# A change to a kernel

A Trainium2 kernel in Tile for eight cores. Each change is traced through the code before it is run; then its result is given, and at the end why.

## The inputs

From the reference program:

~~~python
kernel_name = 'mk_xattn_seq_d2_seqx_r4_44d6f7'
~~~

The reference program's inputs, by name, type and shape, before any split over the cores:

~~~text
x: bfloat16 [2, 512, 320]
ctx_768: bfloat16 [2, 1024, 192]
L0_xattn_Wq: bfloat16 [320, 320]
L0_xattn_Wk: bfloat16 [192, 320]
L0_xattn_Wv: bfloat16 [192, 320]
L0_xattn_Wq_ca: bfloat16 [4, 320]
L0_xattn_Wk_ca: bfloat16 [192, 320]
L0_xattn_Wv_ca: bfloat16 [192, 320]
L0_xattn_Wout: bfloat16 [320, 320]
L0_xattn_b_out: bfloat16 [320]
L1_xattn_n1_g: bfloat16 [320]
L1_xattn_n1_b: bfloat16 [320]
L1_xattn_q1: bfloat16 [320, 320]
L1_xattn_k1: bfloat16 [320, 320]
L1_xattn_v1: bfloat16 [320, 320]
L1_xattn_o1_w: bfloat16 [320, 320]
L1_xattn_o1_b: bfloat16 [320]
L1_xattn_n2_g: bfloat16 [320]
L1_xattn_n2_b: bfloat16 [320]
L1_xattn_q2: bfloat16 [320, 320]
L1_xattn_k2: bfloat16 [192, 320]
L1_xattn_v2: bfloat16 [192, 320]
L1_xattn_o2_w: bfloat16 [320, 320]
L1_xattn_o2_b: bfloat16 [320]
L1_xattn_n3_g: bfloat16 [320]
L1_xattn_n3_b: bfloat16 [320]
L1_xattn_ff_w1: bfloat16 [320, 2560]
L1_xattn_ff_b1: bfloat16 [2560]
L1_xattn_ff_w2: bfloat16 [1280, 320]
L1_xattn_ff_b2: bfloat16 [320]
~~~

## The kernel

This version passes the check below.

~~~python
import numpy as np
import ml_dtypes
from concourse import bass, mybir
from concourse.kernels.custom_comms.operand import DstId, remote_transfer
from concourse.libnrt import (
    PhysicalAddress,
    get_dma_mask_from_physical,
    logical_to_physical_core_id,
)
BF = mybir.dt.bfloat16
F32 = mybir.dt.float32
ACT = mybir.ActivationFunctionType
ALU = mybir.AluOpType
POOL = mybir.EngineType.Pool
EPS = 1e-5
CW = 51
def input_shard_spec():
    return {}
def _phys(node4):
    return [logical_to_physical_core_id(lg, node4, trn_type="TRN2") for lg in range(128)]
def _bf(a):
    return np.ascontiguousarray(np.asarray(a, np.float32).astype(ml_dtypes.bfloat16))
def _ap(base, *dims):
    return bass.AP(base.tensor, base.offset, [base.ap[0], *[list(d) for d in dims]])
def kernel(tc, ins, outs):
    nc = tc.nc
    out = outs[0]
    V, A, PE, G, SP = nc.vector, nc.scalar, nc.tensor, nc.gpsimd, nc.sync
    I = {k: v for k, v in ins.items()}
    W0 = lambda n: I["L0_xattn_" + n]
    W1 = lambda n: I["L1_xattn_" + n]
    idx = np.linspace(0, 191, 512).astype(np.int64)
    gat = np.zeros((4, CW, 128), np.float32)
    for q in range(4):
        for r in range(128):
            gat[q, idx[128 * q + r] - 47 * q, r] = 1.0
    msk = np.zeros((128, 4), np.float32)
    for p in range(128):
        msk[p, (p // 16) % 4] = 1.0
    c_gat = nc.inline_tensor(_bf(gat.reshape(4 * CW, 128)), "c_gat")
    c_id = nc.inline_tensor(_bf(np.eye(128)), "c_id")
    msk2 = np.zeros((128, 30), np.float32)
    msk2[:, 0:4] = msk
    for p in range(80):
        msk2[p, 4 + p // 40] = 1.0
    for p in range(128):
        for c in range(3):
            if c * 128 + p < 320:
                msk2[p, 6 + c * 8 + (c * 128 + p) // 40] = 1.0
    c_msk = nc.inline_tensor(_bf(msk2), "c_msk")
    pid = SP.partition_id()
    batch = pid // 4
    quad = pid % 4
    from contextlib import ExitStack
    with ExitStack() as st:
        wp = st.enter_context(tc.sbuf_pool(name="wp", bufs=1))
        kp = st.enter_context(tc.sbuf_pool(name="kp", bufs=2))
        pp = st.enter_context(tc.sbuf_pool(name="pp", bufs=4))
        psS = st.enter_context(tc.psum_pool(name="psS", bufs=2))
        psO = st.enter_context(tc.psum_pool(name="psO", bufs=2))
        psM = st.enter_context(tc.psum_pool(name="psM", bufs=2))
        def wt(name, shape, dt=BF):
            return wp.tile(shape, dt, name=name)
        xf = I["x"][:].flatten_outer_dims()
        cf = I["ctx_768"][:].flatten_outer_dims()
        zer = wt("zer", [128, 512])
        G.memset(zer[:], 0.0)
        warm = wt("warm", [1, 2])
        V.memset(warm[:], 0.0)
        A.activation(warm[:, 1:2], warm[:, 0:1], ACT.Exp)
        ident = wt("ident", [128, 128])
        A.dma_start(out=ident[:], in_=c_id[:, :])
        apid = A.partition_id()
        aquad = apid % 4
        xb = wt("xb", [128, 4, 320])
        for i in range(2):
            SP.dma_start(out=xb[:, 2 * i : 2 * i + 2, :],
                         in_=xf[bass.ds(batch * 512 + 256 * i, 256), :].rearrange("(c p) d -> p c d", p=128))
        ctx = wt("ctx", [128, 8, 192])
        SP.dma_start(out=ctx[:], in_=cf[bass.ds(batch * 1024, 1024), :].rearrange("(p c) d -> p c d", p=128))
        cat = wt("cat", [4, CW])
        SP.dma_start(out=cat[:], in_=cf[bass.ds(batch * 1024 + 1020, 4), bass.ds(quad * 47, CW)])
        wqca = wt("wqca", [4, 8, 64])
        V.memset(wqca[:], 0.0)
        A.dma_start(out=wqca[:, :, 0:40], in_=W0("Wq_ca")[:].rearrange("p (h d) -> p h d", h=8))
        maskb = wt("maskb", [128, 30])
        A.dma_start(out=maskb[:], in_=c_msk[:, :])
        mask = wt("mask", [128, 30], F32)
        G.tensor_copy(out=mask[:], in_=maskb[:])
        def slc(name, src, p, k):
            t = wt(name, [p, k, 80])
            A.dma_start(out=t[:], in_=src[:, bass.ds(aquad * 80, 80)].rearrange("(c p) n -> p c n", p=p))
            return t
        wks = slc("wks", W0("Wk"), 96, 2)
        wqs = wt("wqs", [128, 4, 80])
        for i in range(2):
            A.dma_start(out=wqs[64 * i : 64 * i + 40], in_=W0("Wq")[:, bass.ds(aquad * 80, 80)].rearrange(
                "(t i d) n -> i d t n", t=4, i=2)[i])
        wvs = slc("wvs", W0("Wv"), 96, 2)
        wkp = wt("wkp", [96, 2, 2, 64])
        wqp = wt("wqp", [128, 4, 2, 64])
        V.memset(wkp[:], 0.0)
        V.memset(wqp[:], 0.0)
        def ld192(eng, name, src, pad=0):
            t = wt(name, [96, 2, 320 + pad])
            eng.dma_start(out=t[:, :, 0:320], in_=src[:].rearrange("(c p) n -> p c n", p=96))
            return t
        def ld320(eng, name, src, n=320, pad=0):
            t = wt(name, [128, 3, n + pad])
            eng.dma_start(out=t[:, 0:2, 0:n], in_=src[0:256, :].rearrange("(c p) n -> p c n", p=128))
            eng.dma_start(out=t[0:64, 2, 0:n], in_=src[256:320, :])
            return t
        def ldrow(eng, name, src, n=320):
            t = wt(name, [64, n])
            eng.dma_start(out=t[:], in_=src[:].unsqueeze(0).to_broadcast([64, n]))
            return t
        wq = ld320(SP, "wq", W0("Wq"))
        wkca = ld192(SP, "wkca", W0("Wk_ca"))
        wvca = ld192(SP, "wvca", W0("Wv_ca"))
        wout = ld320(SP, "wout", W0("Wout"))
        gt = wt("gt", [CW, 128])
        SP.dma_start(out=gt[:], in_=c_gat[bass.ds(quad * CW, CW), :])
        b_out = ldrow(SP, "b_out", W0("b_out"))
        xr = wt("xr", [64, 2, 320])
        SP.dma_start(out=xr[:], in_=xf[bass.ds(pid * 128, 128), :].rearrange("(h p) d -> p h d", p=64))
        ctxo = wt("ctxo", [128, 2, 192])
        SP.dma_start(out=ctxo[:], in_=cf[bass.ds(batch * 1024 + quad * 256, 256), :].rearrange("(p c) d -> p c d", p=128))
        k2 = ld192(SP, "k2", W1("k2"), 64)
        v2 = ld192(SP, "v2", W1("v2"))
        lnv = wt("lnv", [6, 320])
        for i, n in enumerate(("n1_g", "n1_b", "n2_g", "n2_b", "n3_g", "n3_b")):
            SP.dma_start(out=lnv[i : i + 1, :], in_=W1(n)[:].unsqueeze(0))
        k1 = ld320(SP, "k1", W1("k1"), pad=64)
        v1 = ld320(SP, "v1", W1("v1"))
        q1 = ld320(SP, "q1", W1("q1"), pad=64)
        o1 = ld320(SP, "o1", W1("o1_w"))
        o1b = ldrow(SP, "o1b", W1("o1_b"))
        q2 = ld320(SP, "q2", W1("q2"), pad=64)
        o2 = ld320(SP, "o2", W1("o2_w"))
        o2b = ldrow(SP, "o2b", W1("o2_b"))
        w1 = wt("w1", [128, 3, 2560])
        w2 = wt("w2", [128, 10, 320])
        def load_ff(after):
            V.tensor_copy(out=w1[0:1, 0:2, 0:1], in_=after)
            V.tensor_copy(out=w2[0:1, 0:2, 0:1], in_=after)
            SP.dma_start(out=w1[:, 0:2, :], in_=W1("ff_w1")[0:256, :].rearrange("(c p) n -> p c n", p=128))
            SP.dma_start(out=w1[0:64, 2, :], in_=W1("ff_w1")[256:320, :])
            SP.dma_start(out=w1[64:65, 2, :], in_=W1("ff_b1")[:].unsqueeze(0))
            SP.dma_start(out=w2[:], in_=W1("ff_w2")[:].rearrange("(c p) n -> p c n", p=128))
        fb2 = ldrow(SP, "fb2", W1("ff_b2"))
        def dup_tail(w):
            kn = w.shape[1]
            if kn == 2:
                G.tensor_copy(out=w[:, :, 320:384], in_=w[:, :, 256:320])
            else:
                G.tensor_copy(out=w[:, 0:2, 320:384], in_=w[:, 0:2, 256:320])
                G.tensor_copy(out=w[0:64, 2, 320:384], in_=w[0:64, 2, 256:320])
        ones = wt("ones", [1, 64])
        G.memset(ones[:], 1.0)
        rall = wt("rall", [128, 64], F32)
        G.memset(rall[:], 1.0)
        nhalf = wt("nhalf", [64, 1], F32)
        G.memset(nhalf[:], -0.5)
        v0a = wt("v0a", [128, 8, 2, 41])
        G.memset(v0a[:, :, :, 40:41], 1.0)
        v2o = wt("v2o", [128, 2, 10, 33])
        G.memset(v2o[:, :, :, 32:33], 1.0)
        k2o = wt("k2o", [128, 3, 256])
        xa = wt("xa", [128, 4, 8, 64])
        V.memset(xa[:, :, :, 41:64], 0.0)
        V.memset(xa[:, :, :, 40:41], 1.0)
        vs = [wt("vs%d" % h, [64, 10, 33]) for h in range(2)]
        ks = [wt("ks%d" % h, [128, 64, 3]) for h in range(2)]
        hT = [[[wt("hT%d_%d_%d" % (s, h, c), [128, 64]) for c in range(3)] for h in range(2)] for s in range(3)]
        for h in range(2):
            G.memset(vs[h][:, :, 32:33], 1.0)
            G.memset(hT[2][h][2][64:65, :], 1.0)
        ypay = [wt("ypay%d" % h, [64, 324]) for h in range(2)]
        for h in range(2):
            G.memset(ypay[h][:, 320:324], 0.0)
        kall = [wt("kall%d" % h, [128, 4, 192]) for h in range(2)]
        vall = [wt("vall%d" % h, [128, 2, 330]) for h in range(2)]
        orv = [wt("orv%d" % h, [64, 4, 80]) for h in range(2)]
        k2r = wt("k2r", [128, 4, 768])
        v2r = wt("v2r", [128, 4, 660])
        ybuf = wt("ybuf", [128, 8, 324])
        G.memset(ybuf[:], 0.0)
        cc = st.enter_context(
            tc.collective(
                replica_groups=[list(range(8))],
                shared_outs=[t[:] for t in (*kall, *vall, *orv, k2r, v2r, ybuf)],
                sems=8,
            )
        )
        same = _phys(0) == _phys(1)
        narm = 128 if same else 512
        def peers(arm, dests, per):
            ph = _phys(arm.node_id_4 & 1)
            lg = arm.logical % 128
            base = lg - lg % 8
            me = ph[lg]
            taken, res = 0, []
            for d in dests:
                pd = ph[base + d]
                free = get_dma_mask_from_physical(me, pd) & ~taken
                es = [e for e in range(16) if free >> e & 1][:per]
                assert len(es) == per
                m = sum(1 << e for e in es)
                taken |= m
                res.append((DstId(rid=arm.pa.rid, pnc=PhysicalAddress.from_phys(pd).pnc), m))
            return res
        passed = cc.remote_sem_update_broadcast(cc.sems[4]).ins
        def flat(t):
            return t.rearrange("p a b -> p (a b)") if len(t.shape) == 3 else t
        def send_group(sem, per, build, acquire):
            for arm in tc.SwitchCoreId([POOL], n=narm):
                r = arm.logical % 8
                tr = []
                lo = r - r % 4
                for d, (dst, m) in enumerate(peers(arm, range(lo, lo + 4), 4)):
                    es = [e for e in range(16) if m >> e & 1]
                    pieces = build(r % 4, d)
                    n = 4 // len(pieces)
                    for i, (src, to) in enumerate(pieces):
                        mk = sum(1 << e for e in es[n * i : n * i + n])
                        tr.append(remote_transfer(dst_ids=[dst], dma_engine_mask=mk, remote_sem=cc.sems[sem].sem,
                                                  src=src, dst=to))
                cc.remote_dma_fused(tr)
            cc.wait_inc(cc.sems[sem], 16, acquire=acquire)
        def send_kv(h):
            def build(r, d):
                hb = 64 * (r % 2)
                return [(flat(ks[h][:]), kall[h][:, r, :]), (flat(vs[h][:]), vall[h][hb : hb + 64, r // 2, :])]
            send_group(h, 2, build, [kall[h][:], vall[h][:]])
        def send_o(h):
            def build(r, d):
                return [(on0[h][64 * (d % 2) : 64 * (d % 2) + 64, d // 2, :], orv[h][:, r, :])]
            send_group(5 + h, 4, build, [orv[h][:]])
        def send_k2():
            def build(r, d):
                return [(flat(k2o[:]), k2r[:, r, :]), (v2o[:].rearrange("p c t d -> p (c t d)"), v2r[:, r, :])]
            send_group(7, 2, build, [k2r[:], v2r[:]])
        def send_y(h):
            for arm in tc.SwitchCoreId([POOL], n=narm):
                r = arm.logical % 8
                [(dst, m)] = peers(arm, [0], 8)
                cc.remote_dma_fused([
                    remote_transfer(dst_ids=[dst], dma_engine_mask=m, remote_sem=cc.sems[2 + h].sem,
                                    src=ypay[h][:], dst=ybuf[64 * h : 64 * h + 64, r, :])
                ])
                if r == 0:
                    cc.wait_inc(cc.sems[2 + h], 64, acquire=[ybuf[:]])
        def M(shape, dt=F32, name="M"):
            return psM.tile(shape, dt, name="M")
        def dup(base, n, step=160, cnt=64):
            return _ap(base, (step, 2), (1, cnt))
        def mm(o, l, r, start, stop, **kw):
            return PE.matmul(o, lhsT=l, rhs=r, start=start, stop=stop, **kw)
        bank = [None]
        def keep(n=1, w=180):
            for _ in range(n):
                mm(bank[0][:, 330 : 330 + w], zer[:, 0:128], zer[:, 0:w], False, False, skip_group_check=True)
        def newO(n=1):
            O = psO.tile([128, 512], F32, name="O")
            for _ in range(n):
                mm(O[:, :], zer[:, 0:128], zer[:], True, False, skip_group_check=True)
            bank[0] = O
            return O
        nl = [0]
        def rcp(src, p):
            n = int(np.prod(src.shape[1:]))
            r = rall[0:p, nl[0] : nl[0] + n]
            nl[0] += n
            if len(src.shape) == 3:
                r = r.rearrange("p (a b) -> p a b", a=src.shape[1])
            V.reciprocal(out=r, in_=src)
            return r
        KC = ((0, 128), (1, 128), (2, 64))
        pe = tc.manual_schedule(engines={mybir.EngineType.PE})
        st.enter_context(pe)
        class Pipe:
            def __init__(self):
                self.q = []
            def push(self, scores, outputs):
                P = scores()
                self.q.append(lambda: outputs(P))
                if len(self.q) > 2:
                    self.q.pop(0)()
            def flush(self):
                while self.q:
                    self.q.pop(0)()
        pipe = Pipe()
        Oca = newO(9)
        xbT = wt("xbT", [128, 4, 512])
        for c in range(4):
            o, i = xa[:, c, :, 0:40], xb[:, c].rearrange("p (h d) -> p h d", h=8)
            V.tensor_copy(out=o, in_=i)
        for t in range(4):
            ps = M([128, 512], BF)
            for c in range(4):
                PE.transpose(ps[:, c * 128 : (c + 1) * 128], xa[:, c, 2 * t : 2 * t + 2, :].rearrange("p h d -> p (h d)"), ident[:])
            if t % 2 == 0:
                A.copy(out=xbT[:, t, :], in_=ps[:])
            else:
                V.tensor_copy(out=xbT[:, t, :], in_=ps[:])
                for _ in range(2):
                    mm(Oca[:, :], zer[:, 0:128], zer[:], True, False, skip_group_check=True)
        ps = M([128, 4, CW])
        for t in range(4):
            mm(ps[:, t, :], wqca[:, 2 * t : 2 * t + 2, :].rearrange("p h d -> p (h d)"), cat[:], True, True)
        qc = wt("qc", [128, 4, CW])
        V.tensor_copy(out=qc[:], in_=ps[:])
        V.tensor_copy(out=wkp[:, :, :, 0:40], in_=wks[:].rearrange("p c (h d) -> p c h d", h=2))
        for i in range(2):
            V.tensor_copy(out=wqp[64 * i : 64 * i + 40, :, :, 0:40],
                          in_=wqs[64 * i : 64 * i + 40].rearrange("p c (h d) -> p c h d", h=2))
        ctxT = wt("ctxT", [96, 2, 1024])
        def ctx_tr(hf):
            for k in range(2):
                ps = M([96, 512], BF)
                for c in range(4):
                    PE.transpose(ps[:, c * 128 : (c + 1) * 128], ctx[:, hf * 4 + c, 96 * k : 96 * k + 96], ident[:])
                if k == 0 or hf:
                    V.tensor_copy(out=ctxT[:, k, hf * 512 : hf * 512 + 512], in_=ps[:])
                else:
                    A.copy(out=ctxT[:, k, hf * 512 : hf * 512 + 512], in_=ps[:])
        ctx_tr(0)
        q0T = wt("q0T", [128, 512])
        ps = M([128, 512])
        for t in range(4):
            mm(ps[:], wqp[:, t].rearrange("p h d -> p (h d)"), xbT[:, t, :], t == 0, t == 3)
        A.copy(out=q0T[:], in_=ps[:])
        k0T = wt("k0T", [128, 1024])
        def k0proj(hf):
            ps = M([128, 512])
            for k in range(2):
                mm(ps[:], wkp[:, k].rearrange("p h d -> p (h d)"), ctxT[:, k, hf * 512 : hf * 512 + 512], k == 0, k == 1)
            V.tensor_copy(out=k0T[:, hf * 512 : hf * 512 + 512], in_=ps[:])
        def v0proj(hf):
            ps = M([128, 4, 80])
            for c in range(4):
                for k in range(2):
                    mm(ps[:, c, :], ctxT[:, k, (hf * 4 + c) * 128 : (hf * 4 + c + 1) * 128], wvs[:, k, :], k == 0, k == 1)
            V.tensor_copy(out=v0a[:, 4 * hf : 4 * hf + 4, :, 0:40], in_=ps[:].rearrange("p c (h d) -> p c h d", h=2))
        S40 = 40.0**-0.5
        Ocav = Oca[0:CW, 0:328].rearrange("p (h d) -> p h d", h=8)
        def ca_scores(g):
            S = psS.tile([128, 2, 512], F32, name="S")
            for c in range(2):
                for t in range(4):
                    for i in range(2):
                        o = (c * 4 + t) * CW
                        r = slice(64 * i, 64 * i + 64)
                        mm(S[:, i, o : o + CW], xbT[r, t, (2 * g + c) * 128 : (2 * g + c + 1) * 128], qc[r, t, :], True, True)
            P = pp.tile([128, 2, 8 * CW], BF, name="Pc")
            A.activation(P[:], S[:, :, 0 : 8 * CW], ACT.Exp, scale=S40)
            return P
        def ca_out(g, P):
            for c in range(2):
                for hd in range(8):
                    o = (c * 4 + hd // 2) * CW
                    mm(Ocav[:, hd, :], P[:, hd % 2, o : o + CW], xa[:, 2 * g + c, hd, 0:41],
                       False, g == 1 and c == 1, skip_group_check=True)
        def norm_ca(O, name):
            rc = rcp(O[:, :, 40], CW)
            hs = wt(name, [CW, 320])
            V.tensor_tensor(out=hs[:].rearrange("p (h d) -> p h d", h=8), in0=O[:, :, 0:40],
                            in1=rc.unsqueeze(2).to_broadcast([CW, 8, 40]), op=ALU.mult)
            return hs
        Pc0 = ca_scores(0)
        k0proj(0)
        ctx_tr(1)
        Pc1 = ca_scores(1)
        O0 = [None, None]
        on0 = [wt("on0_%d" % h, [128, 2, 80]) for h in range(2)]
        q0v = q0T[:].rearrange("p (r h q) -> p r h q", r=4, h=2)
        def l0_scores(h, g):
            S = psS.tile([128, 2, 512], F32, name="S")
            for c in range(2):
                for hd in range(2):
                    mm(S[:, hd, c * 256 : (c + 1) * 256], k0T[64 * hd : 64 * hd + 64, (2 * g + c) * 128 : (2 * g + c + 1) * 128],
                       q0v[64 * hd : 64 * hd + 64, :, h, :], True, True)
            P = pp.tile([128, 2, 512], BF, name="P")
            A.activation(P[:], S[:], ACT.Exp, scale=S40)
            return P
        def l0_out(h, g, P):
            if O0[h] is None:
                Oh = newO()
                O0[h] = Oh[:, 0:164].rearrange("p (a b d) -> p a b d", a=2, b=2)
            n = 128 if g < 2 else 127
            for c in range(2):
                for b in range(2):
                    for hd in range(2):
                        mm(O0[h][:, b, hd, :], P[0:n, hd, c * 256 + b * 128 : c * 256 + b * 128 + 128], v0a[0:n, 2 * g + c, hd, :],
                           False, g == 3 and c == 1, skip_group_check=True)
            keep(2)
            if g == 3:
                l0_done(h)
        def l0_group(h, g):
            pipe.push(lambda: l0_scores(h, g), lambda P: l0_out(h, g, P))
        def l0_done(h):
            rc = rcp(O0[h][:, :, :, 40], 128)
            V.tensor_tensor(out=on0[h][:].rearrange("p b (h d) -> p b h d", h=2), in0=O0[h][:, :, :, 0:40],
                            in1=rc.unsqueeze(3).to_broadcast([128, 2, 2, 40]), op=ALU.mult)
            send_o(h)
        def tr64(src, dt=BF):
            ps = M([128, 3, 64], BF)
            for c, n in KC:
                PE.transpose(ps[0:n, c, :], src[:, c * 128 : c * 128 + n], ident[0:64, 0:64])
            OT = kp.tile([128, 3, 64], BF, name="OT")
            V.tensor_copy(out=OT[:, 0:2, :], in_=ps[:, 0:2, :])
            V.tensor_copy(out=OT[0:64, 2, :], in_=ps[0:64, 2, :])
            return OT
        def o_norm(O, npair, d, h):
            rc = rcp(O[:, :, 2 * d], 128)
            On = kp.tile([64, npair, 2, d], BF, name="On")
            for i in range(2):
                sl = slice(64 * i, 64 * i + 64)
                V.tensor_tensor(out=On[:, :, i, :], in0=O[sl, :, i * d : (i + 1) * d],
                                in1=rc[sl].unsqueeze(2).to_broadcast([64, npair, d]), op=ALU.mult)
            return tr64(On[:].rearrange("p t i d -> p (t i d)"))
        def o_proj(OT, w, extra, resid, name, h, bnext):
            ps = M([64, 320])
            if extra is not None:
                mm(ps[:], extra[0], extra[1], True, False)
            for c, n in KC:
                mm(ps[:], OT[0:n, c, :], w[0:n, c, :], extra is None and c == 0, c == 2)
            x = wt("%s%d" % (name, h), [64, 320], F32)
            V.tensor_tensor(out=x[:], in0=ps[:], in1=resid, op=ALU.add)
            xn = wt("%s%dn" % (name, h), [64, 320], F32)
            return x, xn, bnext
        def resid_next(x, xn, bnext):
            G.tensor_tensor(out=xn[:], in0=x[:], in1=bnext[:], op=ALU.add)
        def lnorm(x, s, h):
            bs = kp.tile([64, 6], F32, name="bs")
            V.bn_stats(out=bs[:], in_=x[:])
            ag = kp.tile([64, 2], F32, name="ag")
            V.bn_aggr(out=ag[:], in_=bs[:])
            rs = kp.tile([64, 1], F32, name="rs")
            ve = kp.tile([64, 1], F32, name="ve")
            V.tensor_scalar(out=ve[:], in0=ag[:, 1:2], scalar1=EPS, scalar2=None, op0=ALU.add)
            G.tensor_tensor(out=rs[:], in0=ve[:], in1=nhalf[:], op=ALU.pow)
            z = kp.tile([64, 320], BF, name="z")
            V.tensor_scalar(out=z[:], in0=x[:], scalar1=ag[:, 0:1], scalar2=rs[:], op0=ALU.subtract, op1=ALU.mult)
            ps = M([128, 2, 64], BF)
            pb = M([128, 64], BF)
            tp = (ps[:, 0, :], pb[:], ps[0:64, 1, :])
            for c, n in KC:
                PE.transpose(tp[c], z[:, c * 128 : c * 128 + n], ident[0:64, 0:64])
            for c, n in KC:
                g, b = lnT[0:n, c, 2 * s : 2 * s + 1], lnT[0:n, c, 2 * s + 1 : 2 * s + 2]
                if c == 1:
                    A.activation(hT[s][h][c][0:n, :], tp[c], ACT.Identity, scale=g, bias=b)
                else:
                    V.tensor_scalar(out=hT[s][h][c][0:n, :], in0=tp[c], scalar1=g, scalar2=b, op0=ALU.mult, op1=ALU.add)
            keep(3)
            return hT[s][h]
        def qkT(w, hs):
            ps = M([128, 3, 64])
            for u in range(3):
                for c, n in KC:
                    mm(ps[:, u, :], w[0:n, c, 128 * u : 128 * u + 128], hs[c][0:n, :], c == 0, c == 2)
            return ps
        def qbd(ps):
            qb = kp.tile([128, 3, 4, 64], BF, name="qb")
            qt = kp.tile([128, 3, 64], BF, name="qt")
            V.tensor_copy(out=qt[:], in_=ps[:])
            for j in range(4):
                V.tensor_scalar(out=qb[:, :, j, :], in0=qt[:], scalar1=mask[:, j : j + 1], scalar2=None, op0=ALU.mult)
            return qb
        def l1_main(O, qb, kfn, vfn, after=None):
            def scores():
                S = psS.tile([128, 2, 512], F32, name="S")
                for u in range(2):
                    for j in range(2):
                        mm(S[:, j, u * 256 : (u + 1) * 256], kfn(64 * j, u),
                           qb()[64 * j : 64 * j + 64, u].rearrange("p s q -> p (s q)"), True, True)
                P = pp.tile([128, 2, 512], BF, name="P")
                A.activation(P[:], S[:], ACT.Exp, scale=0.25)
                return P
            def outputs(P):
                for j in range(2):
                    for u in range(2):
                        for s in range(2):
                            o = u * 256 + s * 128
                            p = 4 * u + 2 * j + s
                            mm(O()[:, p, :], P[:, j, o : o + 128], vfn(p), False, False, skip_group_check=True)
                keep(2)
            pipe.push(scores, outputs)
        def l1_tail(O, qb, kfns, vfns, last):
            n = len(kfns)
            w = 256 * (n // 2)
            def scores():
                S = psS.tile([128, 2, 512], F32, name="S")
                for c in range(n):
                    b = 64 * (c % 2)
                    mm(S[:, c % 2, (c // 2) * 256 : (c // 2) * 256 + 256], kfns[c](b, 2),
                       qb()[b : b + 64, 2].rearrange("p s q -> p (s q)"), True, True)
                P = pp.tile([128, 2, 512], BF, name="P")
                A.activation(P[:, :, 0:w], S[:, :, 0:w], ACT.Exp, scale=0.25)
                return P
            def outputs(P):
                for c in range(n):
                    for s in range(2):
                        o = (c // 2) * 256 + s * 128
                        mm(O()[:, 8 + s, :], P[:, c % 2, o : o + 128], vfns[c](8 + s), False, last and c == n - 1,
                           skip_group_check=True)
                keep(2)
            pipe.push(scores, outputs)
        tok = [_ap(ctxT[:, k, 4 * 128 + 127 : 4 * 128 + 128], (128, 4)) for k in range(2)]
        wqT = wt("wqT", [128, 3, 320])
        caU = wt("caU", [32, 320])
        caK = wt("caK", [128, 3, 32])
        def wq_tr():
            ps = M([128, 3, 320], BF)
            for u, m in KC:
                for c, n in KC:
                    PE.transpose(ps[0:m, u, c * 128 : c * 128 + n], wq[0:n, c, 128 * u : 128 * u + m], ident[0:n, 0:n])
            A.copy(out=wqT[:, 0:2, :], in_=ps[:, 0:2, :])
            A.copy(out=wqT[0:64, 2, :], in_=ps[0:64, 2, :])
        def tok_bd():
            t = wt("tokbd", [128, 2, 3, 8, 4])
            ps = M([128, 2, 3, 4])
            for i, w in enumerate((wkca, wvca)):
                for c, n in KC:
                    for k in range(2):
                        mm(ps[0:n, i, c, :], w[:, k, 128 * c : 128 * c + n], tok[k], k == 0, k == 1)
            for c, n in KC:
                mk = mask[0:n, 6 + 8 * c : 14 + 8 * c].unsqueeze(1).unsqueeze(3).to_broadcast([n, 2, 8, 4])
                V.tensor_tensor(out=t[0:n, :, c], in0=ps[0:n, :, c].unsqueeze(2).to_broadcast([n, 2, 8, 4]), in1=mk, op=ALU.mult)
            return t
        l0_group(0, 0)
        l0_group(0, 1)
        k0proj(1)
        ca_out(0, Pc0)
        ca_out(1, Pc1)
        cahs = norm_ca(Ocav, "cahs1")
        v0proj(0)
        l0_group(0, 2)
        wq_tr()
        l0_group(0, 3)
        v0proj(1)
        bd = tok_bd()
        l0_group(1, 0)
        caT = wt("caT", [128, 3, CW])
        ps = M([128, 3, 64], BF)
        for c, n in KC:
            PE.transpose(ps[0:n, c, 0:CW], cahs[:, c * 128 : c * 128 + n], ident[0:CW, 0:CW])
        V.tensor_copy(out=caT[:, 0:2, :], in_=ps[:, 0:2, 0:CW])
        V.tensor_copy(out=caT[0:64, 2, :], in_=ps[0:64, 2, 0:CW])
        ps = M([128, 3, 32])
        for u, m in KC:
            for c, n in KC:
                mm(ps[0:m, u, :], wqT[0:n, c, 128 * u : 128 * u + m], bd[0:n, 0, c].rearrange("p h t -> p (h t)"), c == 0, c == 2)
        V.tensor_copy(out=caK[:, 0:2, :], in_=ps[:, 0:2, :])
        V.tensor_copy(out=caK[0:64, 2, :], in_=ps[0:64, 2, :])
        l0_group(1, 1)
        ps = M([CW, 8, 4])
        for c, n in KC:
            mm(ps[:].rearrange("p h t -> p (h t)"), caT[0:n, c, :], caK[0:n, c, :], c == 0, c == 2)
        P2 = wt("P2", [CW, 8, 4], F32)
        A.activation(P2[:], ps[:], ACT.Exp, scale=S40)
        P2s = wt("P2s", [CW, 8], F32)
        V.tensor_reduce(out=P2s[:], in_=P2[:], axis=mybir.AxisListType.X, op=ALU.add)
        rc = rcp(P2s[:], CW)
        P2n = wt("P2n", [CW, 32])
        V.tensor_tensor(out=P2n[:].rearrange("p (h t) -> p h t", h=8), in0=P2[:],
                        in1=rc.unsqueeze(2).to_broadcast([CW, 8, 4]), op=ALU.mult)
        l0_group(1, 2)
        xrb = wt("xrb", [64, 2, 320], F32)
        G.tensor_tensor(out=xrb[:], in0=xr[:], in1=b_out[:].unsqueeze(1).to_broadcast([64, 2, 320]), op=ALU.add)
        lnT = wt("lnT", [128, 3, 6], F32)
        ps = M([128, 3, 6], BF)
        for c, n in KC:
            PE.transpose(ps[0:n, c, :], lnv[:, c * 128 : c * 128 + n], ident[0:6, 0:6])
        V.tensor_copy(out=lnT[:, 0:2, :], in_=ps[:, 0:2, :])
        V.tensor_copy(out=lnT[0:64, 2, :], in_=ps[0:64, 2, :])
        dup_tail(k1)
        dup_tail(q1)
        ps = M([32, 320])
        for c, n in KC:
            mm(ps[:], bd[0:n, 1, c].rearrange("p h t -> p (h t)"), wout[0:n, c, :], c == 0, c == 2)
        V.tensor_copy(out=caU[:], in_=ps[:])
        P2T = wt("P2T", [32, 128])
        ps = M([32, 128])
        mm(ps[:], P2n[:], gt[:], True, True)
        V.tensor_copy(out=P2T[:], in_=ps[:])
        def k2v2():
            dup_tail(k2)
            ctoT = wt("ctoT", [96, 2, 256])
            ps = M([96, 2, 256], BF)
            for k in range(2):
                for c in range(2):
                    PE.transpose(ps[:, k, c * 128 : c * 128 + 128], ctxo[:, c, 96 * k : 96 * k + 96], ident[:])
            A.copy(out=ctoT[:], in_=ps[:])
            yield
            for us in ((0, 1), (2,)):
                ps = M([128, 2, 256])
                for i, u in enumerate(us):
                    for k in range(2):
                        mm(ps[:, i, :], k2[:, k, 128 * u : 128 * u + 128], ctoT[:, k, :], k == 0, k == 1)
                V.tensor_copy(out=k2o[:, us[0] : us[-1] + 1, :], in_=ps[:, 0 : len(us), :])
                yield
            for c in range(2):
                ps = M([128, 320])
                for k in range(2):
                    mm(ps[:], ctoT[:, k, c * 128 : (c + 1) * 128], v2[:, k, :], k == 0, k == 1)
                V.tensor_copy(out=v2o[:, c, :, 0:32], in_=ps[:].rearrange("p (t d) -> p t d", t=10))
                yield
        X1, QB1 = [None, None], [None, None]
        def chainA(h):
            OT = tr64(flat(orv[h][:]))
            keep(2)
            yield
            x1, *nx = o_proj(OT, wout, (P2T[:, 64 * h : 64 * h + 64], caU[:]), xrb[:, h, :], "x1", h, o1b)
            keep(16)
            yield
            hs = lnorm(x1, 0, h)
            yield
            pk = qkT(k1, hs)
            V.tensor_copy(out=ks[h][:].rearrange("p q u -> p u q"), in_=pk[:])
            ps = M([64, 320])
            for c, n in KC:
                mm(ps[:], hs[c][0:n, :], v1[0:n, c, :], c == 0, c == 2)
            A.copy(out=vs[h][:, :, 0:32], in_=ps[:].rearrange("p (t d) -> p t d", t=10))
            send_kv(h)
            yield
            QB1[h] = qbd(qkT(q1, hs))
            resid_next(x1, *nx)
            X1[h] = nx[0]
            yield
        def step(g, n=1):
            for _ in range(n):
                next(g, None)
        cA = [chainA(0), chainA(1)]
        kv = k2v2()
        l0_group(1, 3)
        step(cA[0])
        pipe.flush()
        O1 = [None, None]
        step(cA[0])
        step(kv, 1)
        step(cA[0], 3)
        step(cA[1])
        step(cA[1])
        for h in range(2):
            O1[h] = newO()[:, 0:330].rearrange("p (t d) -> p t d", t=10)
        def kself(kh, c):
            def f(base, u):
                return _ap(kall[kh][base : base + 64, 2 * c, u : u + 1], (3, 128))
            return f
        def vself(kh, c):
            return lambda p: vall[kh][:, c, p * 33 : (p + 1) * 33]
        def selftail(qh, kh, last):
            l1_tail(lambda: O1[qh], lambda: QB1[qh], [kself(kh, c) for c in range(2)], [vself(kh, c) for c in range(2)], last)
        def selfpart(qh, kh, last, mid=lambda: None):
            for c in range(2):
                l1_main(lambda: O1[qh], lambda: QB1[qh], kself(kh, c), vself(kh, c))
                mid()
            selftail(qh, kh, last)
        l1_main(lambda: O1[0], lambda: QB1[0], kself(0, 0), vself(0, 0))
        step(cA[1])
        l1_main(lambda: O1[0], lambda: QB1[0], kself(0, 1), vself(0, 1))
        step(cA[1], 9)
        selftail(0, 0, False)
        step(kv)
        selfpart(1, 0, False, lambda: step(kv))
        step(kv, 9)
        send_k2()
        selfpart(0, 1, True)
        def chainB(h):
            OT = o_norm(O1[h], 10, 16, h)
            keep(2)
            yield
            x2, *nx = o_proj(OT, o1, None, X1[h][:], "x2", h, o2b)
            keep(16)
            yield
            hs = lnorm(x2, 1, h)
            resid_next(x2, *nx)
            yield
            QB2[h] = qbd(qkT(q2, hs))
            X2[h] = nx[0]
            yield
        dup_tail(q2)
        X2, QB2 = [None, None], [None, None]
        cB = [chainB(0), chainB(1)]
        O, qb = lambda: O1[1], lambda: QB1[1]
        l1_main(O, qb, kself(1, 0), vself(1, 0))
        l1_main(O, qb, kself(1, 1), vself(1, 1))
        step(cB[0])
        l1_tail(O, qb, [kself(1, c) for c in range(2)], [vself(1, c) for c in range(2)], True)
        step(cB[0])
        pipe.flush()
        step(cB[0], 9)
        step(cB[1])
        load_ff(QB2[0][0:1, 0:2, 0, 0:1])
        def kx(c):
            def f(base, u):
                return k2r[base : base + 64, c // 2, u * 256 + (c % 2) * 128 : u * 256 + (c % 2) * 128 + 128]
            return f
        def vx(c):
            return lambda p: v2r[:, c // 2, (c % 2) * 330 + p * 33 : (c % 2) * 330 + (p + 1) * 33]
        O2 = [None, None]
        def cross(h, g, c):
            if O2[h] is None:
                O2[h] = newO()[:, 0:330].rearrange("p (t d) -> p t d", t=10)
            O, qb = lambda: O2[h], lambda: QB2[h]
            if c < 4:
                l1_main(O, qb, kx(4 * g + c), vx(4 * g + c))
            else:
                cs = range(4 * g, 4 * g + 4)
                l1_tail(O, qb, [kx(c) for c in cs], [vx(c) for c in cs], g == 1)
        X3, H3 = [None, None], [None, None]
        def chainC(h):
            OT = o_norm(O2[h], 10, 16, h)
            keep(2)
            yield
            x3, *nx = o_proj(OT, o2, None, X2[h][:], "x3", h, fb2)
            keep(16)
            yield
            H3[h] = lnorm(x3, 2, h)
            resid_next(x3, *nx)
            X3[h] = nx[0]
            yield
        def ffproj(hs, off):
            ps = psS.tile([128, 2, 512], F32, name="S")
            f = ps[:].rearrange("p a b -> p (a b)")
            for u in range(10):
                for c, n in ((0, 128), (1, 128), (2, 65)):
                    mm(f[:, u * 64 : (u + 1) * 64], w1[0:n, c, off + u * 128 : off + (u + 1) * 128], hs[c][0:n, :], c == 0, c == 2)
            return f
        cC = [chainC(0), chainC(1)]
        for g in range(2):
            for c in range(5):
                cross(0, g, c)
                if c in (1, 2, 3):
                    step(cB[1])
        cross(1, 0, 0)
        for c in range(1, 5):
            cross(1, 0, c)
            step(cC[0])
        for c in range(5):
            cross(1, 1, c)
        pipe.flush()
        step(cC[1], 9)
        for h in range(2):
            fg = ffproj(H3[h], 1280)
            ge = kp.tile([128, 640], BF, name="ge")
            A.activation(ge[:], fg[:, 0:640], ACT.Gelu)
            fa = ffproj(H3[h], 0)
            pr = kp.tile([128, 640], BF, name="pr")
            V.tensor_tensor(out=pr[:], in0=fa[:, 0:640], in1=ge[:], op=ALU.mult)
            ps = M([64, 320])
            for u in range(10):
                mm(ps[:], pr[:, u * 64 : (u + 1) * 64], w2[:, u, :], u == 0, u == 9)
            V.tensor_tensor(out=ypay[h][:, 0:320], in0=ps[:], in1=X3[h][:], op=ALU.add)
            send_y(h)
            SP.dma_start(out=out[:].flatten_outer_dims().rearrange("(r a p) f -> a p r f", r=8, a=2)[h],
                         in_=ybuf[64 * h : 64 * h + 64, :, 0:320])
        cc.wait_inc(cc.sems[4], passed.remote_sem_inc(), acquire=[ybuf[:]])
~~~

## The check

Each version is built for the chip and then run in the instruction-level simulator with its race detector on. The run must end, and the outputs must be finite and agree with the reference within bounds. A version can fail by a data race, a semaphore race, a deadlock, NaN or inf, wrong values, a read of memory that it has not written, or a refusal by the build. The simulator fills memory that was never written with NaN and refuses most reads of bytes that still belong to an earlier tile. Tile gives a tile its slot at its first write; tiles of one tag take their slots in the order in which the code first writes them, while other ready work may be reordered; a deadlock over slots is found when the kernel is built.

## Change 1, to the kernel above

~~~diff
--- before.py
+++ after.py
@@ -109,6 +109,7 @@
             t = wt(name, [128, 3, n + pad])
             eng.dma_start(out=t[:, 0:2, 0:n], in_=src[0:256, :].rearrange("(c p) n -> p c n", p=128))
             eng.dma_start(out=t[0:64, 2, 0:n], in_=src[256:320, :])
+            G.memset(t[64:128, 2, :], 0.0)
             return t
         def ldrow(eng, name, src, n=320):
             t = wt(name, [64, n])
@@ -144,6 +145,7 @@
             V.tensor_copy(out=w1[0:1, 0:2, 0:1], in_=after)
             V.tensor_copy(out=w2[0:1, 0:2, 0:1], in_=after)
             SP.dma_start(out=w1[:, 0:2, :], in_=W1("ff_w1")[0:256, :].rearrange("(c p) n -> p c n", p=128))
+            G.memset(w1[64:128, 2, :], 0.0)
             SP.dma_start(out=w1[0:64, 2, :], in_=W1("ff_w1")[256:320, :])
             SP.dma_start(out=w1[64:65, 2, :], in_=W1("ff_b1")[:].unsqueeze(0))
             SP.dma_start(out=w2[:], in_=W1("ff_w2")[:].rearrange("(c p) n -> p c n", p=128))
@@ -153,8 +155,7 @@
             if kn == 2:
                 G.tensor_copy(out=w[:, :, 320:384], in_=w[:, :, 256:320])
             else:
-                G.tensor_copy(out=w[:, 0:2, 320:384], in_=w[:, 0:2, 256:320])
-                G.tensor_copy(out=w[0:64, 2, 320:384], in_=w[0:64, 2, 256:320])
+                G.tensor_copy(out=w[:, :, 320:384], in_=w[:, :, 256:320])
         ones = wt("ones", [1, 64])
         G.memset(ones[:], 1.0)
         rall = wt("rall", [128, 64], F32)
@@ -171,16 +172,21 @@
         V.memset(xa[:, :, :, 40:41], 1.0)
         vs = [wt("vs%d" % h, [64, 10, 33]) for h in range(2)]
         ks = [wt("ks%d" % h, [128, 64, 3]) for h in range(2)]
-        hT = [[[wt("hT%d_%d_%d" % (s, h, c), [128, 64]) for c in range(3)] for h in range(2)] for s in range(3)]
+        hT = [[[wt("hT%d_%d_%d" % (s, h, c), [128, 128 if s == 0 else 64]) for c in range(3)] for h in range(2)] for s in range(3)]
         for h in range(2):
             G.memset(vs[h][:, :, 32:33], 1.0)
-            G.memset(hT[2][h][2][64:65, :], 1.0)
+            for c in range(3):
+                G.memset(hT[0][h][c][:, 64:128], 0.0)
         ypay = [wt("ypay%d" % h, [64, 324]) for h in range(2)]
         for h in range(2):
             G.memset(ypay[h][:, 320:324], 0.0)
         kall = [wt("kall%d" % h, [128, 4, 192]) for h in range(2)]
         vall = [wt("vall%d" % h, [128, 2, 330]) for h in range(2)]
-        orv = [wt("orv%d" % h, [64, 4, 80]) for h in range(2)]
+        orv = [wt("orv%d" % h, [64, 384]) for h in range(2)]
+        Onp = [wt("Onp%d" % h, [64, 384]) for h in range(2)]
+        zp = [wt("zp%d" % h, [64, 384]) for h in range(2)]
+        for t in (*orv, *Onp, *zp):
+            G.memset(t[:, 320:384], 0.0)
         k2r = wt("k2r", [128, 4, 768])
         v2r = wt("v2r", [128, 4, 660])
         ybuf = wt("ybuf", [128, 8, 324])
@@ -234,7 +240,7 @@
             send_group(h, 2, build, [kall[h][:], vall[h][:]])
         def send_o(h):
             def build(r, d):
-                return [(on0[h][64 * (d % 2) : 64 * (d % 2) + 64, d // 2, :], orv[h][:, r, :])]
+                return [(on0[h][64 * (d % 2) : 64 * (d % 2) + 64, d // 2, :], orv[h][:, r * 80 : (r + 1) * 80])]
             send_group(5 + h, 4, build, [orv[h][:]])
         def send_k2():
             def build(r, d):
@@ -403,28 +409,27 @@
             V.tensor_tensor(out=on0[h][:].rearrange("p b (h d) -> p b h d", h=2), in0=O0[h][:, :, :, 0:40],
                             in1=rc.unsqueeze(3).to_broadcast([128, 2, 2, 40]), op=ALU.mult)
             send_o(h)
-        def tr64(src, dt=BF):
+        def tr64(src):
             ps = M([128, 3, 64], BF)
-            for c, n in KC:
-                PE.transpose(ps[0:n, c, :], src[:, c * 128 : c * 128 + n], ident[0:64, 0:64])
+            for c in range(3):
+                PE.transpose(ps[:, c, :], src[:, c * 128 : (c + 1) * 128], ident[0:64, 0:64])
             OT = kp.tile([128, 3, 64], BF, name="OT")
-            V.tensor_copy(out=OT[:, 0:2, :], in_=ps[:, 0:2, :])
-            V.tensor_copy(out=OT[0:64, 2, :], in_=ps[0:64, 2, :])
+            V.tensor_copy(out=OT[:], in_=ps[:])
             return OT
         def o_norm(O, npair, d, h):
             rc = rcp(O[:, :, 2 * d], 128)
-            On = kp.tile([64, npair, 2, d], BF, name="On")
+            On = Onp[h][:, 0:320].rearrange("p (t i d) -> p t i d", t=npair, i=2)
             for i in range(2):
                 sl = slice(64 * i, 64 * i + 64)
                 V.tensor_tensor(out=On[:, :, i, :], in0=O[sl, :, i * d : (i + 1) * d],
                                 in1=rc[sl].unsqueeze(2).to_broadcast([64, npair, d]), op=ALU.mult)
-            return tr64(On[:].rearrange("p t i d -> p (t i d)"))
+            return tr64(Onp[h])
         def o_proj(OT, w, extra, resid, name, h, bnext):
             ps = M([64, 320])
             if extra is not None:
                 mm(ps[:], extra[0], extra[1], True, False)
-            for c, n in KC:
-                mm(ps[:], OT[0:n, c, :], w[0:n, c, :], extra is None and c == 0, c == 2)
+            for c in range(3):
+                mm(ps[:], OT[:, c, :], w[:, c, :], extra is None and c == 0, c == 2)
             x = wt("%s%d" % (name, h), [64, 320], F32)
             V.tensor_tensor(out=x[:], in0=ps[:], in1=resid, op=ALU.add)
             xn = wt("%s%dn" % (name, h), [64, 320], F32)
@@ -440,26 +445,27 @@
             ve = kp.tile([64, 1], F32, name="ve")
             V.tensor_scalar(out=ve[:], in0=ag[:, 1:2], scalar1=EPS, scalar2=None, op0=ALU.add)
             G.tensor_tensor(out=rs[:], in0=ve[:], in1=nhalf[:], op=ALU.pow)
-            z = kp.tile([64, 320], BF, name="z")
-            V.tensor_scalar(out=z[:], in0=x[:], scalar1=ag[:, 0:1], scalar2=rs[:], op0=ALU.subtract, op1=ALU.mult)
+            z = zp[h]
+            V.tensor_scalar(out=z[:, 0:320], in0=x[:], scalar1=ag[:, 0:1], scalar2=rs[:], op0=ALU.subtract, op1=ALU.mult)
             ps = M([128, 2, 64], BF)
             pb = M([128, 64], BF)
-            tp = (ps[:, 0, :], pb[:], ps[0:64, 1, :])
-            for c, n in KC:
-                PE.transpose(tp[c], z[:, c * 128 : c * 128 + n], ident[0:64, 0:64])
-            for c, n in KC:
-                g, b = lnT[0:n, c, 2 * s : 2 * s + 1], lnT[0:n, c, 2 * s + 1 : 2 * s + 2]
+            tp = (ps[:, 0, :], pb[:], ps[:, 1, :])
+            for c in range(3):
+                PE.transpose(tp[c], z[:, c * 128 : (c + 1) * 128], ident[0:64, 0:64])
+            for c in range(3):
+                g, b = lnT[:, c, 2 * s : 2 * s + 1], lnT[:, c, 2 * s + 1 : 2 * s + 2]
+                o = hT[s][h][c][:, 0:64]
                 if c == 1:
-                    A.activation(hT[s][h][c][0:n, :], tp[c], ACT.Identity, scale=g, bias=b)
+                    A.activation(o, tp[c], ACT.Identity, scale=g, bias=b)
                 else:
-                    V.tensor_scalar(out=hT[s][h][c][0:n, :], in0=tp[c], scalar1=g, scalar2=b, op0=ALU.mult, op1=ALU.add)
+                    V.tensor_scalar(out=o, in0=tp[c], scalar1=g, scalar2=b, op0=ALU.mult, op1=ALU.add)
             keep(3)
             return hT[s][h]
         def qkT(w, hs):
             ps = M([128, 3, 64])
             for u in range(3):
-                for c, n in KC:
-                    mm(ps[:, u, :], w[0:n, c, 128 * u : 128 * u + 128], hs[c][0:n, :], c == 0, c == 2)
+                for c in range(3):
+                    mm(ps[:, u, :], w[:, c, 128 * u : 128 * u + 128], hs[c][:, 0:64], c == 0, c == 2)
             return ps
         def qbd(ps):
             qb = kp.tile([128, 3, 4, 64], BF, name="qb")
@@ -509,7 +515,8 @@
             pipe.push(scores, outputs)
         tok = [_ap(ctxT[:, k, 4 * 128 + 127 : 4 * 128 + 128], (128, 4)) for k in range(2)]
         wqT = wt("wqT", [128, 3, 320])
-        caU = wt("caU", [32, 320])
+        caU = wt("caU", [128, 320])
+        G.memset(caU[:], 0.0)
         caK = wt("caK", [128, 3, 32])
         def wq_tr():
             ps = M([128, 3, 320], BF)
@@ -570,6 +577,8 @@
         xrb = wt("xrb", [64, 2, 320], F32)
         G.tensor_tensor(out=xrb[:], in0=xr[:], in1=b_out[:].unsqueeze(1).to_broadcast([64, 2, 320]), op=ALU.add)
         lnT = wt("lnT", [128, 3, 6], F32)
+        V.memset(lnT[64:128, 2, :], 0.0)
+        V.memset(lnT[64:65, 2, 5:6], 1.0)
         ps = M([128, 3, 6], BF)
         for c, n in KC:
             PE.transpose(ps[0:n, c, :], lnv[:, c * 128 : c * 128 + n], ident[0:6, 0:6])
@@ -580,11 +589,12 @@
         ps = M([32, 320])
         for c, n in KC:
             mm(ps[:], bd[0:n, 1, c].rearrange("p h t -> p (h t)"), wout[0:n, c, :], c == 0, c == 2)
-        V.tensor_copy(out=caU[:], in_=ps[:])
-        P2T = wt("P2T", [32, 128])
+        V.tensor_copy(out=caU[0:32, :], in_=ps[:])
+        P2T = wt("P2T", [128, 128])
+        G.memset(P2T[:], 0.0)
         ps = M([32, 128])
         mm(ps[:], P2n[:], gt[:], True, True)
-        V.tensor_copy(out=P2T[:], in_=ps[:])
+        V.tensor_copy(out=P2T[0:32, :], in_=ps[:])
         def k2v2():
             dup_tail(k2)
             ctoT = wt("ctoT", [96, 2, 256])
@@ -609,7 +619,7 @@
                 yield
         X1, QB1 = [None, None], [None, None]
         def chainA(h):
-            OT = tr64(flat(orv[h][:]))
+            OT = tr64(orv[h])
             keep(2)
             yield
             x1, *nx = o_proj(OT, wout, (P2T[:, 64 * h : 64 * h + 64], caU[:]), xrb[:, h, :], "x1", h, o1b)
@@ -619,10 +629,10 @@
             yield
             pk = qkT(k1, hs)
             V.tensor_copy(out=ks[h][:].rearrange("p q u -> p u q"), in_=pk[:])
-            ps = M([64, 320])
-            for c, n in KC:
-                mm(ps[:], hs[c][0:n, :], v1[0:n, c, :], c == 0, c == 2)
-            A.copy(out=vs[h][:, :, 0:32], in_=ps[:].rearrange("p (t d) -> p t d", t=10))
+            ps = M([128, 320])
+            for c in range(3):
+                mm(ps[:], hs[c][:], v1[:, c, :], c == 0, c == 2)
+            A.copy(out=vs[h][:, :, 0:32], in_=ps[0:64].rearrange("p (t d) -> p t d", t=10))
             send_kv(h)
             yield
             QB1[h] = qbd(qkT(q1, hs))
@@ -726,8 +736,8 @@
             ps = psS.tile([128, 2, 512], F32, name="S")
             f = ps[:].rearrange("p a b -> p (a b)")
             for u in range(10):
-                for c, n in ((0, 128), (1, 128), (2, 65)):
-                    mm(f[:, u * 64 : (u + 1) * 64], w1[0:n, c, off + u * 128 : off + (u + 1) * 128], hs[c][0:n, :], c == 0, c == 2)
+                for c in range(3):
+                    mm(f[:, u * 64 : (u + 1) * 64], w1[:, c, off + u * 128 : off + (u + 1) * 128], hs[c][:], c == 0, c == 2)
             return f
         cC = [chainC(0), chainC(1)]
         for g in range(2):
~~~

### Trace

1. Hunks in the diff's order.
 - `ld320`: Pool memset of `t[64:128, 2, :]` on wq, wout, k1, v1, q1, o1, q2, o2.
 - `load_ff`: Pool memset of `w1[64:128, 2, :]`, before the DMAs to rows 0:64 and 64:65 of that chunk.
 - `dup_tail`: one copy over all 128 partitions.
 - `hT`: s=0 tiles grow to [128,128] with columns 64:128 zeroed; the ones row of `hT[2][h][2]` goes.
 - `orv` becomes [64,384]; `Onp` and `zp` are new; columns 320:384 are zeroed.
 - `send_o`: destination is `orv[h][:, r * 80 : (r + 1) * 80]`.
 - `tr64`, `o_norm`, `o_proj`, `lnorm`, `qkT`: full 128-row chunks; tags On and z leave `kp`.
 - `caU` and `P2T` become 128 rows, zeroed first. `lnT` rows 64:128 of chunk 2 are set.
 - `chainA`: the v1 product has 128 output rows. `ffproj`: K=128 on all chunks.

2. Weights. Does any c=2 product now read unwritten weight rows? For k1 the tile is [128,3,384]. The DMAs fill `t[:, 0:2, 0:320]` and `t[0:64, 2, 0:320]`; the memset fills `t[64:128, 2, 0:384]`. Columns 320:384 of rows 0:64 in chunk 2, and of chunks 0 and 1, come from `G.tensor_copy(out=w[:, :, 320:384], in_=w[:, :, 256:320])`, whose source is fully written. k1 and q1 are duplicated before `chainA`, q2 by `dup_tail(q2)` before `cB` runs. k2 has `w.shape[1]` 2 and keeps its branch. wout, v1, o1 and o2 have no pad. All rows have a writer.

3. w1. The memset writes rows 64..127 of chunk 2 and the bias DMA then writes row 64. Could the zero land after the bias? The two overlap in one tile and are issued memset first, so Tile's write-after-write tracking makes the DMA wait. The DMA to rows 0:64 is disjoint. The memset starts at partition 64 in SBUF, which Pool can write. Result: row 64 is ff_b1, rows 65..127 are zero.

4. The ones row. The removed `G.memset(hT[2][h][2][64:65, :], 1.0)` must be replaced, or the feed-forward bias vanishes. Now `V.memset(lnT[64:128, 2, :], 0.0)` and `V.memset(lnT[64:65, 2, 5:6], 1.0)`. In `lnorm` with s=2, c=2, scale is column 4 and bias is column 5. Row 64 is then z·0 + 1 = 1, with z there from `zp[h][:, 320:384]`, which is zero and finite. Rows 65..127 give 0·0 + 0 = 0. For s=0 the columns are 0 and 1, for s=1 they are 2 and 3, all zero on these rows, so row 64 is 0 there. The later copies into `lnT` write `[:, 0:2, :]` and `[0:64, 2, :]`, so they do not overwrite the 1. The bias is preserved.

5. `lnorm` transposes. `z[:, 256:384]` is [64,128]; the output `ps[:, 1, :]` is [128,64] with the identity [64,64]. Each run is 64 bf16 elements, even and contiguous; the Trainium skill's PSUM page says such pairs each land at their own address. All 128 partitions are written before `tensor_scalar` reads them, and c=1 sits in another tile, `pb`, read by ScalarE. `lnT[:, c, ...]` is a full [128,1] fp32 operand.

6. `zp` and `Onp` are single copies per h instead of two rotating slots. `zp[0]` is written three times, for s=0,1,2. The s=1 write must follow the s=0 transposes; Tile tracks that, and those transposes come earlier in PE order and feed x2 itself. `Onp[h]` is written in `chainB(h)` and `chainC(h)` with the same relation. `On` is `Onp[h][:, 0:320].rearrange(...)` with t=10, i=2, so d=16 and its flat order equals the old tile's. No cycle arises.

7. `orv`. Before: [64,4,80] flattened, source r at offset 80r. Now: columns 80r..80r+79, r=3 ending at 319. The same 160 bytes per partition are sent, on the same masks and semaphores 5 and 6, so wait counts do not change. The pad memset covers 320:384, disjoint from every remote write, so there is no race over it; it is also issued before `tc.collective`, as the `ybuf` memset is. `chainA` reads `orv[h]` after `acquire=[orv[h][:]]`, which covers the whole tile. The pad bytes are written and stay zero. `tr64` transposes c=2 to rows 64..127 of zeros, and `OT[:]` copies 128×3×64, all written.

8. `o_proj`. Chunk 2, rows 64..127: OT 0, weight 0, product 0. The extra term uses `P2T[:, 64h:64h+64]` and `caU[:]`, each 128 rows, zeroed by Pool, with V copying `[0:32]` afterwards. That overlap orders memset before copy. Start and stop are as before: the extra starts, c=2 stops.

9. Could the Pool memset of `P2T` sit behind `send_o(0)`'s wait and deadlock? The pushes up to (1,1) are (0,0),(0,1),(0,2),(0,3),(1,0),(1,1); the last of these pops (0,3), so `send_o(0)` precedes that memset in code. In code order V's copy then waits at worst for the peers' first `orv` data. Each peer sends that after its own `on0[0]` product, which comes before its `P2T` copy and needs nothing from `P2T`. Tile may reorder ready work, but the send is never a consumer of `P2T`. `w1`'s memset behind `send_k2`'s wait has the same shape: no k2/v2 payload needs w1.

10. The v1 product: lhsT `hs[c][:]` is [128,128], rhs [128,320], output [128,320] fp32 = 1280 bytes, inside one bank. Columns 64:128 of hT are zeroed for h=0,1 and c=0..2, so rows 64..127 are zero and unread; `ps[0:64]` feeds `vs`. `qkT` takes `hs[c][:, 0:64]`, correct for both [128,128] and [128,64]. `ffproj` uses `hT[2]`, [128,64], matching its 64-column slots.

11. Space: hT +6·128 = 768 bytes, orv +256, Onp and zp +3072, On and z −2560: about 1.5 KiB per partition more. PSUM tags and bank counts are unchanged. The loop name `t` at kernel level is rebound by later loops, and the helpers hold their own `t`.

12. Weighing: each widened operand has a writer for every new row, and zeros stand on both sides of the padded products. The riskiest new access is chunk 2 of `hT[2]` at row 64, which carries the bias; `V.memset(lnT[64:65, 2, 5:6], 1.0)` closes it. The unseen part is how the collective treats a partly remote-written `orv`, for which `ybuf` has the same pattern. The forecast is that the version passes.

Verdict before the run: it passes the check (chance of passing: 88 in 100).

### Result

The version passed the check.

## Why change 1 passed

A near version was refused by the build:

~~~text
AssertionError: Memset output 0 (caU_416) accesses 96 partitions starting at partition 32; an SBUF/PSUM operand of a non-DMA instruction must start at partition 0 (up to 128 partitions), 64 (up to 64) or 32 or 96 (up to 32)
~~~

From that version to this one:

~~~diff
--- before.py
+++ after.py
@@ -517,5 +517,5 @@
         wqT = wt("wqT", [128, 3, 320])
         caU = wt("caU", [128, 320])
-        V.memset(caU[32:128, :], 0.0)
+        G.memset(caU[:], 0.0)
         caK = wt("caK", [128, 3, 32])
         def wq_tr():
@@ -592,5 +592,5 @@
         V.tensor_copy(out=caU[0:32, :], in_=ps[:])
         P2T = wt("P2T", [128, 128])
-        V.memset(P2T[32:128, :], 0.0)
+        G.memset(P2T[:], 0.0)
         ps = M([32, 128])
         mm(ps[:], P2n[:], gt[:], True, True)
~~~

The place most easily broken is the zeroing of the rows added to `caU` and `P2T`. Both grow to 128 rows, while the data still arrives by copies into `[0:32, :]`.

The near version zeroed only the new rows, with `V.memset(caU[32:128, :], 0.0)`. That operand starts at partition 32 and spans 96 partitions. The rule comes from the build message: a non-DMA operand may start at 0 (up to 128 partitions), 64 (up to 64), or 32 or 96 (up to 32). 96 exceeds 32, so the build refused it. The message names `caU`; `V.memset(P2T[32:128, :], 0.0)` has the same start and span, so likely it would be refused too (not run).

Here `G.memset(caU[:], 0.0)` and `G.memset(P2T[:], 0.0)` start at 0 and span 128. The memset also moved from `V` to `G`, but the message turns on start and span, not on the engine.

The full memset now overlaps the copy into rows 0 to 31. Tile orders the copy after it as a tracked write after write, so the data survives and rows 32 to 127 stay zero.

The memsets that this change adds on part of a tile's rows fit the rule too: `t[64:128, 2, :]`, `w1[64:128, 2, :]` and `lnT[64:128, 2, :]` start at 64 with 64 partitions, and `lnT[64:65, 2, 5:6]` has one.

On a chip. No chip run of this version is shown, and a pass in the simulator leaves that open.

The trace in hindsight. The forecast was right. Step 8 decided the near version's spot: it has both tiles zeroed whole and the `[0:32]` copies ordered afterwards. It did not test the start partition and span; step 3 said only that its memset "starts at partition 64 in SBUF, which Pool can write", without setting its 64 rows against a limit.

Step 9 is false where it says "V's copy then waits at worst for the peers' first `orv` data": `cc.wait_inc` by default executes nothing and holds no engine, so the Pool memset of `P2T` is not behind that count; later accesses of `orv` are. The same holds for its "`send_k2`'s wait".

Step 12 left open a partly remote-written `orv`; the pass settles that for the simulator. Its claim that `ybuf` "has the same pattern" is false: `send_y` writes only to core 0, where the eight senders' two halves cover all of `ybuf`, and on the other cores no remote write reaches it.

To carry over. When a tile is widened and only its new rows are cleared by a compute instruction, check the start partition together with the span: a start of 32 or 96 allows at most 32 partitions, so rows 32 to 127 cannot be one operand.
